# A change to a kernel

A Trainium2 kernel in Tile for eight cores. Each change is traced through the code before it is run; then its result is given, and at the end why.

## The inputs

From the reference program:

~~~python
kernel_name = 'mk_seq_preln_d1_jaxref_r4_715302'
~~~

The reference program's inputs, by name, type and shape, before any split over the cores:

~~~text
L0_attn_x: bfloat16 [2, 1024, 512]
L0_attn_Wr: bfloat16 [512, 512]
L0_attn_Wf: bfloat16 [512, 512]
L0_attn_Wc: bfloat16 [512, 512]
L0_attn_Wo: bfloat16 [512, 512]
L0_attn_ln_scale: bfloat16 [512]
L0_ffn_w_gate: bfloat16 [512, 8]
L0_ffn_w1: bfloat16 [8, 512, 2048]
L0_ffn_w2: bfloat16 [8, 2048, 512]
~~~

## The kernel

This version passes the check below.

~~~python
import numpy as np
import ml_dtypes
from concourse import mybir, bass
BF = mybir.dt.bfloat16
F32 = mybir.dt.float32
I32 = mybir.dt.int32
U32 = mybir.dt.uint32
ALU = mybir.AluOpType
ACT = mybir.ActivationFunctionType
AX = ("core_a", "core_b", "hbm")
GROUPS = [list(range(8))]
EPS = 1e-5
BIG = 8192.0
def input_shard_spec():
    return {
        "L0_attn_x": ("core_a", ("core_b", "hbm"), None),
        "L0_ffn_w1": (AX, None, None),
        "L0_ffn_w2": (AX, None, None),
    }
def _consts():
    p = np.arange(128)
    cb = np.zeros((128, 464), np.float32)
    cb[:, 0:128] = np.eye(128)
    cb[:, 128:256] = (p[:, None] < p[None, :])
    cb[:, 256:384] = p[None, :] - 128
    k = cb[:, 384:464].reshape(128, 16, 5)
    j = np.arange(16)[None, :]
    k[:, :, 0] = 2 * p[:, None] + j % 2
    k[:, :, 1] = j // 2
    k[:, :, 2] = p[:, None]
    k[:, :, 3] = j // 2 + 8 * (j % 2)
    k[:, :, 4] = 1.0
    cf = np.zeros((128, 24), np.float32)
    cf[:, 0:8] = np.arange(8)
    cf[:, 8:16] = 1.0
    cf[:, 8] = 0.0
    cf[:, 12] = 0.0
    cf[:, 17:24:2] = 1.0
    return cb.astype(ml_dtypes.bfloat16), cf
def kernel(tc, ins, outs):
    nc = tc.nc
    V, G, S, T = nc.vector, nc.gpsimd, nc.scalar, nc.tensor
    out = outs[0][:, :, :].rearrange("b s d -> (b s) d")
    x_in = ins["L0_attn_x"][:, :, :].rearrange("b (p t) d -> p (b t) d", p=128)
    cb_np, cf_np = _consts()
    cb_d = nc.inline_tensor(cb_np, name="cb_const")
    cf_d = nc.inline_tensor(cf_np, name="cf_const")
    def wv(n):
        return ins[n][:, :].rearrange("(k p) n -> p k n", p=128)
    with tc.sbuf_pool(name="sb", bufs=1) as P, tc.psum_pool(name="ps", bufs=1) as PS:
        def sb(shape, dt, name):
            return P.tile(shape, dt, name=name)
        cg = sb([128, 9, 8], F32, "cg")
        info = sb([128, 8, 2], F32, "info")
        xd = nc.dram_tensor("x2_all", [2048, 512], BF)
        xdv = xd[:, :].rearrange("(t r p) f -> t p r f", t=2, p=128)
        xg = [sb([128, 512], BF, f"xg{ct}") for ct in range(2)]
        stg = sb([128, 8, 6], F32, "stg")
        idxa = sb([128, 8, 2], I32, "idxa")
        fa = [sb([128, 8, 512], BF, f"fa{t}") for t in range(2)]
        xt = sb([128, 2, 512], BF, "xt")
        cb = sb([128, 464], BF, "cb")
        cf = sb([128, 24], F32, "cf")
        W = {n: sb([128, 4, 512], BF, "w_" + n) for n in ("Wf", "Wc", "Wr", "Wo")}
        lns = sb([128, 4], BF, "lns")
        wg = sb([128, 4, 8], BF, "wg")
        w1 = sb([128, 4, 2048], BF, "w1")
        w2 = sb([128, 16, 512], BF, "w2")
        nc.sync.dma_start(out=xt[:, 0], in_=x_in[:, 0])
        nc.scalar.dma_start(out=xt[:, 1], in_=x_in[:, 1])
        S.preload_act_table(ACT.Silu)
        nc.sync.dma_start(out=cb[:, 0:128], in_=cb_d[:, 0:128])
        nc.sync.dma_start(out=W["Wf"][:], in_=wv("L0_attn_Wf"))
        nc.sync.dma_start(out=cf[:], in_=cf_d[:, :])
        nc.sync.dma_start(out=wg[:], in_=ins["L0_ffn_w_gate"][:, :].rearrange("(k p) e -> p k e", p=128))
        nc.sync.dma_start(out=W["Wc"][:], in_=wv("L0_attn_Wc"))
        nc.sync.dma_start(out=lns[:], in_=ins["L0_attn_ln_scale"][:].rearrange("(k p) -> p k", p=128))
        nc.sync.dma_start(out=W["Wr"][:], in_=wv("L0_attn_Wr"))
        nc.sync.dma_start(out=W["Wo"][:], in_=wv("L0_attn_Wo"))
        nc.sync.dma_start(out=cb[:, 128:464], in_=cb_d[:, 128:464])
        w1v = ins["L0_ffn_w1"][0].rearrange("(k p) f -> p k f", p=128)
        for k in range(4):
            nc.sync.dma_start(out=w1[:, k, :], in_=w1v[:, k, :])
        ident = cb[:, 0:128]
        triu = cb[:, 128:256]
        iota_m = cb[:, 256:384]
        kst = cb[:, 384:464].rearrange("p (j c) -> p j c", j=16)
        ones_t = sb([128, 2, 128], BF, "ones_t")
        ones, ones512 = ones_t[:, 0], ones_t[:, 1]
        pid = nc.partition_id()
        wz = sb([128, 512], BF, "wz")
        V.memset(wz[:], 0.0)
        sm = PS.tile([128, 512], F32, name="sm")
        sm0, sm1 = sm[:, 0:160], sm[:, 160:320]
        dm = PS.tile([128, 512], F32, name="dm")
        def spin(n):
            for _ in range(n):
                T.matmul(dm[:], lhsT=wz[:, 0:128], rhs=wz[:], start=True, stop=True)
        spin(11)
        nh = sb([128, 1], F32, "nh")
        G.memset(nh[:], -0.5)
        G.memset(ones, 1.0)
        G.memset(ones512, 1.0 / 512)
        G.memset(cg[:, 0, :], 0.0)
        sc = sb([128, 33], F32, "sc")
        G.memset(sc[:, 0:1], 0.0)
        mex = sb([128, 9], BF, "mex")
        G.memset(mex[:, 0:1], 0.0)
        for ct in range(2):
            G.memset(xg[ct][:], 0.0)
        outs_all = [cg[:, 1:9, :], info[:], xd[:, :], stg[:], idxa[:], fa[0][:], fa[1][:]]
        with tc.collective(replica_groups=GROUPS, shared_outs=outs_all, sems=10) as cc, tc.manual_schedule():
            mv1 = sb([128, 2, 2], F32, "mv1")
            rs1 = sb([128, 2], F32, "rs1")
            ve1 = sb([128, 2], F32, "ve1")
            ve2 = sb([128, 2], F32, "ve2")
            sd1 = sb([128, 2], F32, "sd1")
            xn = sb([128, 2, 512], BF, "xn")
            xnT = sb([128, 4, 2, 128], BF, "xnT")
            def ln1_stats(t):
                st = sb([128, 6], F32, f"st_a{t}")
                V.bn_stats(out=st[:], in_=xt[:, t, :])
                V.bn_aggr(out=mv1[:, t, :], in_=st[:])
                V.tensor_scalar_add(ve1[:, t:t + 1], mv1[:, t, 1:2], EPS)
                G.tensor_tensor(out=rs1[:, t:t + 1], in0=ve1[:, t:t + 1], in1=nh[:], op=ALU.pow)
            def ln1_apply(t):
                V.tensor_scalar(out=xn[:, t, :], in0=xt[:, t, :], scalar1=mv1[:, t, 0:1],
                                scalar2=rs1[:, t:t + 1], op0=ALU.subtract, op1=ALU.mult)
                tp = PS.tile([128, 4, 128], BF, name="tp", tag="tp", bufs=2)
                for k in range(4):
                    T.transpose(tp[:, k, :], xn[:, t, k * 128:(k + 1) * 128], ident)
                return tp
            ln1_stats(0)
            ln1_stats(1)
            tp = ln1_apply(0)
            S.copy(xnT[:, :, 0, :], tp[:])
            tp = ln1_apply(1)
            V.tensor_copy(xnT[:, :, 1, :], tp[:])
            spin(1)
            V.scalar_tensor_tensor(out=sd1[:], in0=mv1[:, :, 1], scalar=EPS, in1=rs1[:], op0=ALU.add, op1=ALU.mult)
            pidf = sb([128, 1], F32, "pidf")
            V.tensor_copy(pidf[:], cf[:, 0:8][:, bass.ds(pid, 1)])
            m0 = sb([128, 1], F32, "m0")
            V.tensor_copy(m0[:], cf[:, 8:16][:, bass.ds(pid, 1)])
            om = sb([128, 1], F32, "om")
            V.tensor_copy(om[:], cf[:, 16:24][:, bass.ds(pid, 1)])
            def proj(n, half):
                ps = PS.tile([128, 2, 2, 128], F32, name="mm", tag="mm", bufs=4)
                for h in range(2):
                    m = half * 2 + h
                    for k in range(4):
                        T.matmul(ps[:, h], lhsT=W[n][:, k, m * 128:(m + 1) * 128],
                                 rhs=xnT[:, k], start=(k == 0), stop=(k == 3))
                return ps
            wgm = sb([128, 8], F32, "wgm")
            wgc = sb([128, 4, 8], F32, "wgc")
            wgh = sb([128, 2, 4, 8], BF, "wgh")
            f = sb([128, 4, 2, 128], F32, "f")
            c = sb([128, 4, 2, 128], F32, "c")
            r = sb([128, 4, 2, 128], F32, "r")
            HF = [slice(0, 2), slice(2, 4)]
            for hf in range(2):
                ps = proj("Wf", hf)
                S.activation(out=f[:, HF[hf]], in_=ps[:], func=ACT.Tanh, scale=0.5)
                V.tensor_scalar(out=f[:, HF[hf]], in0=f[:, HF[hf]], scalar1=0.5, scalar2=0.5, op0=ALU.mult, op1=ALU.add)
                V.tensor_scalar_mul(f[:, HF[hf], 0, 0], f[:, HF[hf], 0, 0], m0[:])
            for k in range(4):
                T.matmul(sm0[:, 0:8], lhsT=ones512, rhs=wg[:, k, :], start=(k == 0), stop=(k == 3))
            S.copy(wgm[:], sm0[:, 0:8])
            for k in range(4):
                V.tensor_tensor(out=wgc[:, k], in0=wg[:, k], in1=wgm[:], op=ALU.subtract)
            V.tensor_copy(wgh[:, 0], wgc[:])
            V.tensor_tensor(out=wgh[:, 1], in0=wgc[:], in1=wgh[:, 0], op=ALU.subtract)
            for hf in range(2):
                ps = proj("Wc", hf)
                S.activation(out=c[:, HF[hf]], in_=ps[:], func=ACT.Silu)
            psr = [proj("Wr", hf) for hf in range(2)]
            car = sb([128, 2, 4], F32, "car")
            Fa = [f[:].rearrange("p k t q -> p k q t")] + [sb([128, 4, 256 >> lv], F32, f"F{lv}")[:] for lv in range(1, 8)]
            Ca = [c[:].rearrange("p k t q -> p k q t")] + [sb([128, 4, 256 >> lv], F32, f"C{lv}")[:] for lv in range(1, 8)]
            Fa.append(car[:, 0, :].rearrange("p (k o) -> p k o", o=1))
            Ca.append(car[:, 1, :].rearrange("p (k o) -> p k o", o=1))
            Aa = [sb([128, 4, 256 >> lv], F32, f"A{lv}")[:] if lv else None for lv in range(9)]
            Ba = [sb([128, 4, 256 >> lv], F32, f"B{lv}")[:] if lv else None for lv in range(9)]
            F2m = sb([128, 4, 64], F32, "F2m")
            nb = sb([128, 4, 64], F32, "nb")
            nb1 = sb([128, 4, 64], F32, "nb1")
            ev = sb([128, 4, 128], F32, "ev")
            gm = sb([128, 4], F32, "gm")
            F1, C1 = Fa[1], Ca[1]
            def lr(a, lv, hf):
                a = a[lv - 1][:, HF[hf]]
                if lv == 1:
                    return a[:, :, :, 0], a[:, :, :, 1]
                return a[:, :, 0::2], a[:, :, 1::2]
            for hf in range(2):
                Fl, Fr = lr(Fa, 1, hf)
                G.tensor_tensor(out=F1[:, HF[hf]], in0=Fl, in1=Fr, op=ALU.mult)
            for lv in range(2, 9):
                if lv == 3:
                    G.tensor_tensor(out=Aa[1][:, HF[1]], in0=lr(Fa, 1, 1)[1], in1=lr(Ca, 1, 1)[0], op=ALU.mult)
                G.tensor_tensor(out=Fa[lv], in0=Fa[lv - 1][:, :, 0::2], in1=Fa[lv - 1][:, :, 1::2], op=ALU.mult)
            def tree_a(lv, hf, eng=V):
                eng.tensor_tensor(out=Aa[lv][:, HF[hf]], in0=lr(Fa, lv, hf)[1], in1=lr(Ca, lv, hf)[0], op=ALU.mult)
            def tree_b(lv, hf):
                V.scalar_tensor_tensor(out=Ba[lv][:, HF[hf]], in0=lr(Fa, lv, hf)[1], scalar=1.0, in1=lr(Ca, lv, hf)[1],
                                       op0=ALU.subtract, op1=ALU.mult)
            def tree_c(lv, hf):
                V.tensor_tensor(out=Ca[lv][:, HF[hf]], in0=Aa[lv][:, HF[hf]], in1=Ba[lv][:, HF[hf]], op=ALU.subtract)
            def fix(eng, lv):
                eng.tensor_tensor(out=Aa[lv], in0=Ca[lv], in1=Ca[lv - 1][:, :, 0::2], op=ALU.subtract)
                eng.tensor_tensor(out=Aa[lv], in0=Aa[lv], in1=Fa[lv], op=ALU.mult)
            def fix_add(eng, lv):
                st = 1 << (lv - 2)
                eng.tensor_tensor(out=nb[:, :, st - 1::st], in0=nb[:, :, st - 1::st], in1=Aa[lv], op=ALU.add)
            tree_a(1, 0)
            tree_b(1, 0)
            tree_c(1, 0)
            tree_b(1, 1)
            tree_a(2, 0)
            tree_b(2, 0)
            tree_c(1, 1)
            S.activation(out=F2m[:], in_=Fa[2], func=ACT.Copy, bias=-1.0)
            tree_c(2, 0)
            tree_a(2, 1)
            tree_b(2, 1)
            tree_a(3, 0)
            tree_c(2, 1)
            G.tensor_tensor(out=nb[:], in0=F2m[:], in1=Ca[2], op=ALU.mult)
            tree_b(3, 0)
            tree_a(3, 1)
            tree_b(3, 1)
            tree_c(3, 0)
            tree_c(3, 1)
            fix(G, 3)
            fix_add(G, 3)
            for lv in range(4, 9):
                tree_a(lv, 0)
                tree_b(lv, 0)
                tree_a(lv, 1)
                tree_b(lv, 1)
                tree_c(lv, 0)
                tree_c(lv, 1)
            fix(G, 4)
            inc = cc.remote_dma_broadcast_einops(cg[:, 1:9, :], car[:].rearrange("p a k -> p (a k)"), remote_sem=cc.sems[0],
                                                 repeat="R p f -> S p R f")
            cc.wait_inc(cc.sems[0], inc, acquire=[cg[:, 1:9, :]])
            fix_add(G, 4)
            for lv in (5, 6, 7, 8):
                fix(V, lv)
            V.scalar_tensor_tensor(out=ev[:], in0=f[:, :, 0], scalar=1.0, in1=c[:, :, 0], op0=ALU.subtract, op1=ALU.mult)
            G.tensor_scalar_sub(gm[:], car[:, 0, :], 1.0)
            G.tensor_tensor(out=gm[:], in0=gm[:], in1=car[:, 0, :], op=ALU.mult)
            G.tensor_scalar_mul(gm[:], gm[:], om[:])
            V.scalar_tensor_tensor(out=nb1[:], in0=F1[:, :, 0::2], scalar=1.0, in1=C1[:, :, 0::2], op0=ALU.subtract, op1=ALU.mult)
            for hf in range(2):
                S.activation(out=r[:, HF[hf]], in_=psr[hf][:], func=ACT.Silu)
            S.preload_act_table(ACT.Gelu_apprx_tanh)
            lnf = sb([128, 4], F32, "lnf")
            S.copy(lnf[:], lns[:])
            woT = sb([128, 4, 512], BF, "woT")
            for kc in range(4):
                tp = PS.tile([128, 4, 128], BF, name="tp", tag="tp", bufs=2)
                for kd in range(4):
                    T.transpose(tp[:, kd, :], W["Wo"][:, kc, kd * 128:(kd + 1) * 128], ident)
                S.copy(woT[:, :, kc * 128:(kc + 1) * 128], tp[:])
            for t in range(2):
                for i in range(8):
                    T.matmul(sm0[:, 64 + 8 * t:72 + 8 * t], lhsT=xnT[:, i % 4, t], rhs=wgh[:, i // 4, i % 4], start=(i == 0), stop=(i == 7))
            for kc in range(4):
                for i in range(8):
                    T.matmul(sm0[:, 32 + kc * 8:40 + kc * 8], lhsT=woT[:, i % 4, kc * 128:(kc + 1) * 128],
                             rhs=wgh[:, i // 4, i % 4], start=(i == 0), stop=(i == 7))
            lx = sb([128, 2, 8], F32, "lx")
            for t in range(2):
                S.activation(out=lx[:, t], in_=sm0[:, 64 + 8 * t:72 + 8 * t], func=ACT.Copy, scale=sd1[:, t:t + 1])
            wog = sb([128, 4, 8], F32, "wog")
            S.copy(wog[:].rearrange("p k e -> p (k e)"), sm0[:, 32:64])
            for k in range(4):
                S.activation(out=r[:, k], in_=r[:, k], func=ACT.Copy, scale=lnf[:, k:k + 1])
            wogh = sb([128, 2, 4, 8], BF, "wogh")
            S.copy(wogh[:, 0], wog[:])
            G.tensor_tensor(out=wogh[:, 1], in0=wog[:], in1=wogh[:, 0], op=ALU.subtract)
            cgv = cg[:, 1:9, :].rearrange("p r (a k) -> p a k r", a=2)
            U = sb([128, 4, 8], F32, "U")
            Fg = sb([128, 4, 8], F32, "Fg")
            V.tensor_copy(Fg[:], cgv[:, 0])
            V.scalar_tensor_tensor(out=U[:], in0=cgv[:, 0], scalar=1.0, in1=cgv[:, 1], op0=ALU.subtract, op1=ALU.mult)
            fix_add(V, 5)
            V.tensor_tensor_scan(out=sc[:, 1:33], data0=Fg[:].rearrange("p k r -> p (k r)"), data1=U[:].rearrange("p k r -> p (k r)"),
                                 initial=0.0, op0=ALU.mult, op1=ALU.subtract)
            fix_add(V, 6)
            hs = sb([128, 4, 129], F32, "hs")
            V.tensor_copy(hs[:, :, 0:1], sc[:, 0:32].rearrange("p (k r) -> p k r", k=4)[:, :, bass.ds(pid, 1)])
            fix_add(V, 7)
            fix_add(V, 8)
            pv = sb([128, 1, 8], F32, "pv")
            G.tensor_copy(pv[:], cg[:, bass.ds(pid, 1), :])
            dl = sb([128, 4], F32, "dl")
            G.tensor_tensor(out=dl[:], in0=car[:, 1, :], in1=pv[:, 0, 4:8], op=ALU.subtract)
            G.tensor_tensor(out=dl[:], in0=dl[:], in1=gm[:], op=ALU.mult)
            G.tensor_tensor(out=dl[:], in0=dl[:], in1=pv[:, 0, 0:4], op=ALU.mult)
            spin(14)
            V.tensor_copy(w2[:, 0, 0:1], hs[:, 0, 0:1])
            w2v = ins["L0_ffn_w2"][0].rearrange("(k p) f -> p k f", p=128)
            for k in range(4):
                nc.sync.dma_start(out=w2[:, 4 * k:4 * k + 4, :], in_=w2v[:, 4 * k:4 * k + 4, :])
            g = [sb([128, 4, 128], BF, f"g{t}") for t in range(2)]
            hsq = [sb([128, 4, 128], BF, f"hsq{t}") for t in range(2)]
            he = sb([128, 4, 128], F32, "he")
            for k in (2, 3, 0, 1):
                V.tensor_tensor_scan(out=hs[:, k, 2::2], data0=Fa[2][:, k], data1=nb[:, k],
                                     initial=hs[:, k, 0:1], op0=ALU.mult, op1=ALU.subtract)
            V.tensor_tensor(out=hs[:, :, 1::2], in0=F1[:, :, 0::2], in1=hs[:, :, 0:128:2], op=ALU.mult)
            V.tensor_tensor(out=hs[:, :, 128], in0=hs[:, :, 128], in1=dl[:], op=ALU.add)
            V.tensor_tensor(out=hs[:, :, 1::2], in0=hs[:, :, 1::2], in1=nb1[:], op=ALU.subtract)
            yps = [PS.tile([128, 512], F32, name="mm", tag="mm", bufs=4) for _ in range(2)]
            for k in (2, 3):
                G.tensor_tensor(out=he[:, k], in0=f[:, k, 0], in1=hs[:, k, 0:128], op=ALU.mult)
                G.tensor_tensor(out=he[:, k], in0=he[:, k], in1=ev[:, k], op=ALU.subtract)
            V.tensor_tensor(out=g[1][:], in0=hs[:, :, 1:129], in1=r[:, :, 1], op=ALU.mult)
            S.activation(out=hsq[1][:], in_=hs[:, :, 1:129], func=ACT.Square)
            V.tensor_tensor(out=he[:, 0:2], in0=f[:, 0:2, 0], in1=hs[:, 0:2, 0:128], op=ALU.mult)
            V.tensor_tensor(out=he[:, 0:2], in0=he[:, 0:2], in1=ev[:, 0:2], op=ALU.subtract)
            S.activation(out=hsq[0][:], in_=he[:], func=ACT.Square)
            smt = [PS.tile([128, 256], F32, name="tp", tag="tp", bufs=2) for _ in range(2)]
            def y_(t):
                for k in range(4):
                    T.matmul(sm1[:, 64 + t:65 + t], lhsT=hsq[t][:, k], rhs=ones[:, 0:1], start=(k == 0), stop=(k == 3))
                for k in range(4):
                    T.matmul(yps[t][:], lhsT=g[t][:, k], rhs=W["Wo"][:, k, :], start=(k == 0), stop=(k == 3))
                for i in range(8):
                    T.matmul(smt[t][:, 0:8], lhsT=g[t][:, i % 4], rhs=wogh[:, i // 4, i % 4], start=(i == 0), stop=(i == 7))
            vh = sb([128, 2], F32, "vh")
            rh = sb([128, 2], F32, "rh")
            mv2 = sb([128, 2, 2], F32, "mv2")
            rs2 = sb([128, 2], F32, "rs2")
            L = sb([128, 2, 8], F32, "L")
            lmax = sb([128, 2, 8], F32, "lmax")
            lidx = sb([128, 2, 8], U32, "lidx")
            idxf = sb([128, 2], F32, "idxf")
            pay = [sb([128, 512], BF, f"pay{t}") for t in range(2)]
            def rh_(t):
                V.tensor_scalar(out=vh[:, t:t + 1], in0=sm1[:, 64 + t:65 + t], scalar1=1.0 / 512, scalar2=EPS, op0=ALU.mult, op1=ALU.add)
                G.tensor_tensor(out=rh[:, t:t + 1], in0=vh[:, t:t + 1], in1=nh[:], op=ALU.pow)
            def x2_(t, d):
                ds_ = slice(256 * d, 256 * d + 256)
                V.scalar_tensor_tensor(out=pay[t][:, ds_], in0=yps[t][:, ds_], scalar=rh[:, t:t + 1], in1=xt[:, t, ds_], op0=ALU.mult, op1=ALU.add)
            pinc = [0, 0]
            def send(t, d):
                ds_ = slice(256 * d, 256 * d + 256)
                sem = cc.sems[1 + t]
                i_ = cc.remote_dma_broadcast_einops(xdv[t][:, :, ds_], pay[t][:, ds_], remote_sem=sem, repeat="R p f -> S p R f")
                pinc[t] += i_
                if d:
                    cc.wait_inc(sem, pinc[t], acquire=[xd[t * 1024:t * 1024 + 1024, :]])
            def route():
                for t in (1, 0):
                    V.scalar_tensor_tensor(out=L[:, t, :], in0=smt[t][:, 0:8], scalar=rh[:, t:t + 1], in1=lx[:, t, :], op0=ALU.mult, op1=ALU.add)
                for t in (1, 0):
                    V.max(out=lmax[:, t, :], in_=L[:, t, :])
                for t in (1, 0):
                    V.max_index(out=lidx[:, t, :], in_max=lmax[:, t, :], in_values=L[:, t, :])
                V.tensor_copy(idxf[:], lidx[:, :, 0])
            y_(1)
            rh_(1)
            V.tensor_tensor(out=g[0][:], in0=he[:], in1=r[:, :, 0], op=ALU.mult)
            y_(0)
            rh_(0)
            x2_(1, 0)
            send(1, 0)
            x2_(1, 1)
            route()
            inc = cc.remote_dma_broadcast_einops(info[:], idxf[:], remote_sem=cc.sems[3], repeat="R p f -> S p R f")
            cc.wait_inc(cc.sems[3], inc, acquire=[info[:]])
            send(1, 1)
            x2_(0, 0)
            send(0, 0)
            x2_(0, 1)
            send(0, 1)
            for t in range(2):
                st = sb([128, 6], F32, f"st_b{t}")
                V.bn_stats(out=st[:], in_=pay[t][:])
                V.bn_aggr(out=mv2[:, t, :], in_=st[:])
            V.tensor_scalar_add(ve2[:], mv2[:, :, 1], EPS)
            for t in range(2):
                G.tensor_tensor(out=rs2[:, t:t + 1], in0=ve2[:, t:t + 1], in1=nh[:], op=ALU.pow)
            nm = sb([128, 16], F32, "nm")
            V.tensor_scalar(out=nm[:], in0=info[:].rearrange("p r t -> p (r t)"), scalar1=pidf[:], scalar2=-1.0, op0=ALU.is_equal, op1=ALU.mult)
            nmv = nm[:].rearrange("p (r t) -> p r t", t=2)
            mpf = sb([128, 8], F32, "mpf")
            mpb = sb([128, 8], BF, "mpb")
            V.tensor_tensor(out=mpf[:], in0=nmv[:, :, 0], in1=nmv[:, :, 1], op=ALU.add)
            V.tensor_copy(mpb[:], mpf[:])
            V.tensor_tensor_scan(out=mex[:, 1:9], data0=mpf[:], data1=mpf[:], initial=0.0, op0=ALU.add, op1=ALU.bypass)
            T.matmul(sm0[:, 128:136], lhsT=triu, rhs=mpb[:], start=True, stop=False)
            T.matmul(sm0[:, 128:136], lhsT=ones, rhs=mex[:, 0:8], start=False, stop=True)
            q = sb([128, 16], F32, "q")
            qv = q[:].rearrange("p (r t) -> p r t", t=2)
            V.tensor_copy(qv[:, :, 0], sm0[:, 128:136])
            V.tensor_tensor(out=qv[:, :, 1], in0=qv[:, :, 0], in1=nmv[:, :, 0], op=ALU.add)
            V.scalar_tensor_tensor(out=q[:], in0=q[:], scalar=256.0, in1=nm[:], op0=ALU.add, op1=ALU.mult)
            cz = sb([128, 2, 16], F32, "cz")
            V.tensor_scalar(out=cz[:, 0], in0=q[:], scalar1=-128.0, scalar2=None, op0=ALU.is_lt)
            V.scalar_tensor_tensor(out=q[:], in0=cz[:, 0], scalar=128.0, in1=q[:], op0=ALU.mult, op1=ALU.add)
            G.tensor_scalar(out=cz[:, 1], in0=cz[:, 0], scalar1=-1.0, scalar2=1.0, op0=ALU.mult, op1=ALU.add)
            ids = sb([128, 16, 2, 5], BF, "ids")
            for ct in range(2):
                G.tensor_tensor(out=ids[:, :, ct], in0=kst, in1=cz[:, ct].unsqueeze(2).to_broadcast([128, 16, 5]), op=ALU.mult)
            H = sb([128, 16, 128], BF, "H")
            for j in range(16):
                V.tensor_scalar(out=H[:, j], in0=iota_m, scalar1=q[:, j:j + 1], scalar2=None, op0=ALU.is_equal)
            for j in range(16):
                T.matmul(sm0[:, 80:90], lhsT=H[:, j], rhs=ids[:, j].rearrange("p a b -> p (a b)"), start=(j == 0), stop=(j == 15))
            spin(9)
            sl = sb([128, 2, 5], F32, "sl")
            tk = sb([128, 2, 2], F32, "tk")
            tv = sb([128, 2], F32, "tv")
            tki = sb([128, 2, 2], I32, "tki")
            V.tensor_copy(sl[:], sm0[:, 80:90].rearrange("p (a b) -> p a b", a=2))
            V.tensor_scalar(out=tv[:], in0=sl[:, :, 4], scalar1=-BIG, scalar2=BIG, op0=ALU.mult, op1=ALU.add)
            V.scalar_tensor_tensor(out=tk[:, 1], in0=sl[:, :, 3], scalar=128.0, in1=sl[:, :, 2], op0=ALU.mult, op1=ALU.add)
            V.scalar_tensor_tensor(out=tk[:, 0], in0=sl[:, :, 1], scalar=256.0, in1=sl[:, :, 0], op0=ALU.mult, op1=ALU.add)
            V.tensor_tensor(out=tki[:, 1], in0=tk[:, 1], in1=tv[:], op=ALU.add)
            V.tensor_tensor(out=tki[:, 0], in0=tk[:, 0], in1=tv[:], op=ALU.add)
            for ct in range(2):
                G.indirect_dma_start(out=xg[ct][:], out_offset=None, in_=xd[:, :],
                                     in_offset=bass.IndirectOffsetOnAxis(ap=tki[:, 1, ct:ct + 1], axis=0),
                                     bounds_check=2047, oob_is_err=False)
            so = sb([128, 2, 3], F32, "so")
            zt = sb([128, 2, 8], F32, "zt")
            zd = sb([128, 2, 8], F32, "zd")
            for t in range(2):
                V.tensor_scalar(out=zt[:, t, :], in0=L[:, t, :], scalar1=lmax[:, t, 0:1], scalar2=rs2[:, t:t + 1],
                                op0=ALU.subtract, op1=ALU.mult)
            S.activation(out=zt[:], in_=zt[:], func=ACT.Tanh, scale=0.5)
            V.tensor_copy(so[:, :, 1], rs2[:])
            V.scalar_tensor_tensor(out=so[:, :, 2], in0=mv2[:, :, 0], scalar=-1.0, in1=rs2[:], op0=ALU.mult, op1=ALU.mult)
            V.tensor_scalar(out=zd[:], in0=zt[:], scalar1=-1.0, scalar2=1.0, op0=ALU.mult, op1=ALU.add)
            V.reciprocal(zd[:], zd[:])
            V.scalar_tensor_tensor(out=zt[:], in0=zt[:], scalar=1.0, in1=zd[:], op0=ALU.add, op1=ALU.mult)
            V.tensor_reduce(out=so[:, :, 0], in_=zt[:], axis=mybir.AxisListType.X, op=ALU.add)
            V.reciprocal(so[:, :, 0], so[:, :, 0])
            inc = cc.remote_dma_broadcast_einops(stg[:], so[:].rearrange("p t a -> p (t a)"), remote_sem=cc.sems[4], repeat="R p f -> S p R f")
            cc.wait_inc(cc.sems[4], inc, acquire=[stg[:]])
            inc = cc.remote_dma_broadcast_einops(idxa[:], tki[:, 0], remote_sem=cc.sems[5], repeat="R p f -> S p R f")
            cc.wait_inc(cc.sems[5], inc, acquire=[idxa[:]])
            rc = sb([128, 16, 3], F32, "rc")
            ri = sb([128, 16, 2, 2, 3], BF, "ri")
            stv = stg[:].rearrange("p r (t a) -> p (r t) a", t=2)
            for ct in range(2):
                V.tensor_tensor(out=rc[:], in0=stv, in1=cz[:, ct].unsqueeze(2).to_broadcast([128, 16, 3]), op=ALU.mult)
                V.tensor_copy(ri[:, :, ct, 0], rc[:])
                V.tensor_tensor(out=ri[:, :, ct, 1], in0=rc[:], in1=ri[:, :, ct, 0], op=ALU.subtract)
            for j in range(16):
                T.matmul(sm0[:, 96:108], lhsT=H[:, j], rhs=ri[:, j].rearrange("p a b c -> p (a b c)"), start=(j == 0), stop=(j == 15))
            g2 = sb([128, 2, 2, 3], F32, "g2")
            gsm = sb([128, 2, 3], F32, "gsm")
            V.tensor_copy(g2[:].rearrange("p a b c -> p (a b c)"), sm0[:, 96:108])
            V.tensor_tensor(out=gsm[:], in0=g2[:, :, 0], in1=g2[:, :, 1], op=ALU.add)
            dT = sb([128, 2, 4, 128], BF, "dT")
            xl = sb([128, 2, 512], BF, "xl")
            def rows(ct):
                V.tensor_scalar(out=xl[:, ct], in0=xg[ct][:], scalar1=gsm[:, ct, 1:2], scalar2=gsm[:, ct, 2:3], op0=ALU.mult, op1=ALU.add)
                tp = PS.tile([128, 4, 128], BF, name="tp", tag="tp", bufs=2)
                for d in range(4):
                    T.transpose(tp[:, d, :], xl[:, ct, d * 128:(d + 1) * 128], ident)
                V.tensor_copy(dT[:, ct], tp[:])
            rows(0)
            S.copy(wz[:, 0:1], dT[:, 0, 0, 0:1])
            ov = out.rearrange("(r p t) d -> t r p d", p=128, t=2)
            for t in range(2):
                for a in range(0, 8, 4):
                    S.dma_start(out=ov[t, a:a + 4], in_=xd[t * 1024 + a * 128:t * 1024 + a * 128 + 512, :].rearrange("(r p) d -> r p d", p=128))
            hT = sb([128, 16, 256], BF, "hT")
            scat = []
            def scatter(ct, e):
                s_ = G.indirect_dma_start(out=out, out_offset=bass.IndirectOffsetOnAxis(ap=idxa[:, e, ct:ct + 1], axis=0),
                                          in_=fa[ct][:, e, :], in_offset=None, bounds_check=2047, oob_is_err=False)
                for o in scat:
                    tc.declare_no_dep(s_.ins, o.ins, reason="scatters write disjoint rows")
                scat.append(s_)
            for ct in range(2):
                cs = slice(ct * 128, (ct + 1) * 128)
                for q in range(4):
                    hp = PS.tile([128, 4, 128], F32, name="mm", tag="mm", bufs=4)
                    for i in range(4):
                        fc = q * 4 + i
                        for k in range(4):
                            T.matmul(hp[:, i, :], lhsT=w1[:, k, fc * 128:(fc + 1) * 128], rhs=dT[:, ct, k],
                                     start=(k == 0), stop=(k == 3))
                    S.activation(out=hT[:, q * 4:q * 4 + 4, cs], in_=hp[:], func=ACT.Gelu_apprx_tanh)
                    if ct == 0 and q == 1:
                        rows(1)
                fin = sb([128, 512], BF, f"fin{ct}")
                inc = 0
                for n in range(4):
                    ns = slice(n * 128, (n + 1) * 128)
                    yp = PS.tile([128, 128], F32, name="mm", tag="mm", bufs=4)
                    for fc in range(16):
                        T.matmul(yp[:], lhsT=hT[:, fc, cs], rhs=w2[:, fc, ns], start=(fc == 0), stop=(fc == 15))
                    V.scalar_tensor_tensor(out=fin[:, ns], in0=yp[:], scalar=gsm[:, ct, 0:1], in1=xg[ct][:, ns], op0=ALU.mult, op1=ALU.add)
                    inc += cc.remote_dma_broadcast_einops(fa[ct][:, :, ns], fin[:, ns], remote_sem=cc.sems[6 + ct], repeat="R p f -> S p R f")
                    if ct:
                        scatter(0, 4 + n)
                cc.wait_inc(cc.sems[6 + ct], inc, acquire=[fa[ct][:]])
                for e in range(8 if ct else 4):
                    scatter(ct, e)
~~~

## The check

Each version is built for the chip and then run in the instruction-level simulator with its race detector on. The run must end, and the outputs must be finite and agree with the reference within bounds. A version can fail by a data race, a semaphore race, a deadlock, NaN or inf, wrong values, a read of memory that it has not written, or a refusal by the build. The simulator fills memory that was never written with NaN and refuses most reads of bytes that still belong to an earlier tile. Tile gives a tile its slot at its first write; tiles of one tag take their slots in the order in which the code first writes them, while other ready work may be reordered; a deadlock over slots is found when the kernel is built.

## Change 1, to the kernel above

~~~diff
--- before.py
+++ after.py
@@ -1,6 +1,12 @@
 import numpy as np
 import ml_dtypes
 from concourse import mybir, bass
+from concourse.libnrt import (
+    TRN2_NUM_CORES_PER_NODE,
+    PhysicalAddress,
+    get_dma_mask_from_physical,
+    logical_to_physical_core_id,
+)
 BF = mybir.dt.bfloat16
 F32 = mybir.dt.float32
 I32 = mybir.dt.int32
@@ -37,6 +43,10 @@
     cf[:, 12] = 0.0
     cf[:, 17:24:2] = 1.0
     return cb.astype(ml_dtypes.bfloat16), cf
+NODE = TRN2_NUM_CORES_PER_NODE
+def _routes(slot):
+    phys = [logical_to_physical_core_id(lg, slot, trn_type="TRN2") for lg in range(NODE)]
+    return tuple((p, phys[lg - lg % 8], get_dma_mask_from_physical(p, phys[lg - lg % 8])) for lg, p in enumerate(phys))
 def kernel(tc, ins, outs):
     nc = tc.nc
     V, G, S, T = nc.vector, nc.gpsimd, nc.scalar, nc.tensor
@@ -54,6 +64,8 @@
         info = sb([128, 8, 2], F32, "info")
         xd = nc.dram_tensor("x2_all", [2048, 512], BF)
         xdv = xd[:, :].rearrange("(t r p) f -> t p r f", t=2, p=128)
+        x2a = [sb([128, 8, 512], BF, f"x2a{t}") for t in range(2)]
+        tie = sb([128, 2], BF, "tie")
         xg = [sb([128, 512], BF, f"xg{ct}") for ct in range(2)]
         stg = sb([128, 8, 6], F32, "stg")
         idxa = sb([128, 8, 2], I32, "idxa")
@@ -81,6 +93,8 @@
         w1v = ins["L0_ffn_w1"][0].rearrange("(k p) f -> p k f", p=128)
         for k in range(4):
             nc.sync.dma_start(out=w1[:, k, :], in_=w1v[:, k, :])
+        w2v = ins["L0_ffn_w2"][0].rearrange("(k p) f -> p k f", p=128)
+        nc.sync.dma_start(out=w2[:, 0:4, :], in_=w2v[:, 0:4, :])
         ident = cb[:, 0:128]
         triu = cb[:, 128:256]
         iota_m = cb[:, 256:384]
@@ -99,6 +113,8 @@
         spin(11)
         nh = sb([128, 1], F32, "nh")
         G.memset(nh[:], -0.5)
+        neg1 = sb([128, 2, 8], F32, "neg1")
+        G.memset(neg1[:], -1.0)
         G.memset(ones, 1.0)
         G.memset(ones512, 1.0 / 512)
         G.memset(cg[:, 0, :], 0.0)
@@ -108,7 +124,7 @@
         G.memset(mex[:, 0:1], 0.0)
         for ct in range(2):
             G.memset(xg[ct][:], 0.0)
-        outs_all = [cg[:, 1:9, :], info[:], xd[:, :], stg[:], idxa[:], fa[0][:], fa[1][:]]
+        outs_all = [cg[:, 1:9, :], info[:], xd[:, :], x2a[0][:], x2a[1][:], stg[:], idxa[:], fa[0][:], fa[1][:]]
         with tc.collective(replica_groups=GROUPS, shared_outs=outs_all, sems=10) as cc, tc.manual_schedule():
             mv1 = sb([128, 2, 2], F32, "mv1")
             rs1 = sb([128, 2], F32, "rs1")
@@ -159,22 +175,19 @@
             c = sb([128, 4, 2, 128], F32, "c")
             r = sb([128, 4, 2, 128], F32, "r")
             HF = [slice(0, 2), slice(2, 4)]
-            for hf in range(2):
+            def f_(hf):
                 ps = proj("Wf", hf)
                 S.activation(out=f[:, HF[hf]], in_=ps[:], func=ACT.Tanh, scale=0.5)
-                V.tensor_scalar(out=f[:, HF[hf]], in0=f[:, HF[hf]], scalar1=0.5, scalar2=0.5, op0=ALU.mult, op1=ALU.add)
+                if hf == 0:
+                    V.tensor_scalar(out=f[:, HF[hf]], in0=f[:, HF[hf]], scalar1=0.5, scalar2=0.5, op0=ALU.mult, op1=ALU.add)
+                else:
+                    S.activation(out=f[:, HF[hf]], in_=f[:, HF[hf]], func=ACT.Copy, scale=0.5, bias=0.5)
                 V.tensor_scalar_mul(f[:, HF[hf], 0, 0], f[:, HF[hf], 0, 0], m0[:])
-            for k in range(4):
-                T.matmul(sm0[:, 0:8], lhsT=ones512, rhs=wg[:, k, :], start=(k == 0), stop=(k == 3))
-            S.copy(wgm[:], sm0[:, 0:8])
-            for k in range(4):
-                V.tensor_tensor(out=wgc[:, k], in0=wg[:, k], in1=wgm[:], op=ALU.subtract)
-            V.tensor_copy(wgh[:, 0], wgc[:])
-            V.tensor_tensor(out=wgh[:, 1], in0=wgc[:], in1=wgh[:, 0], op=ALU.subtract)
-            for hf in range(2):
+            def c_(hf):
                 ps = proj("Wc", hf)
                 S.activation(out=c[:, HF[hf]], in_=ps[:], func=ACT.Silu)
-            psr = [proj("Wr", hf) for hf in range(2)]
+            f_(0)
+            c_(0)
             car = sb([128, 2, 4], F32, "car")
             Fa = [f[:].rearrange("p k t q -> p k q t")] + [sb([128, 4, 256 >> lv], F32, f"F{lv}")[:] for lv in range(1, 8)]
             Ca = [c[:].rearrange("p k t q -> p k q t")] + [sb([128, 4, 256 >> lv], F32, f"C{lv}")[:] for lv in range(1, 8)]
@@ -185,6 +198,8 @@
             F2m = sb([128, 4, 64], F32, "F2m")
             nb = sb([128, 4, 64], F32, "nb")
             nb1 = sb([128, 4, 64], F32, "nb1")
+            F1m = sb([128, 4, 64], F32, "F1m")
+            fem = sb([128, 4, 128], F32, "fem")
             ev = sb([128, 4, 128], F32, "ev")
             gm = sb([128, 4], F32, "gm")
             F1, C1 = Fa[1], Ca[1]
@@ -193,13 +208,6 @@
                 if lv == 1:
                     return a[:, :, :, 0], a[:, :, :, 1]
                 return a[:, :, 0::2], a[:, :, 1::2]
-            for hf in range(2):
-                Fl, Fr = lr(Fa, 1, hf)
-                G.tensor_tensor(out=F1[:, HF[hf]], in0=Fl, in1=Fr, op=ALU.mult)
-            for lv in range(2, 9):
-                if lv == 3:
-                    G.tensor_tensor(out=Aa[1][:, HF[1]], in0=lr(Fa, 1, 1)[1], in1=lr(Ca, 1, 1)[0], op=ALU.mult)
-                G.tensor_tensor(out=Fa[lv], in0=Fa[lv - 1][:, :, 0::2], in1=Fa[lv - 1][:, :, 1::2], op=ALU.mult)
             def tree_a(lv, hf, eng=V):
                 eng.tensor_tensor(out=Aa[lv][:, HF[hf]], in0=lr(Fa, lv, hf)[1], in1=lr(Ca, lv, hf)[0], op=ALU.mult)
             def tree_b(lv, hf):
@@ -213,48 +221,77 @@
             def fix_add(eng, lv):
                 st = 1 << (lv - 2)
                 eng.tensor_tensor(out=nb[:, :, st - 1::st], in0=nb[:, :, st - 1::st], in1=Aa[lv], op=ALU.add)
+            def tree_f(lv, hf):
+                Fl, Fr = lr(Fa, lv, hf)
+                G.tensor_tensor(out=Fa[lv][:, HF[hf]], in0=Fl, in1=Fr, op=ALU.mult)
+            tree_f(1, 0)
+            tree_f(2, 0)
             tree_a(1, 0)
             tree_b(1, 0)
             tree_c(1, 0)
-            tree_b(1, 1)
+            f_(1)
+            tree_f(1, 1)
+            tree_f(2, 1)
+            for lv in range(3, 9):
+                G.tensor_tensor(out=Fa[lv], in0=Fa[lv - 1][:, :, 0::2], in1=Fa[lv - 1][:, :, 1::2], op=ALU.mult)
             tree_a(2, 0)
             tree_b(2, 0)
+            tree_c(2, 0)
+            c_(1)
+            S.activation(out=F2m[:], in_=Fa[2], func=ACT.Copy, bias=-1.0)
+            S.activation(out=F1m[:], in_=F1[:, :, 0::2], func=ACT.Copy, bias=-1.0)
+            tree_a(1, 1)
+            tree_b(1, 1)
+            tree_a(3, 0)
             tree_c(1, 1)
-            S.activation(out=F2m[:], in_=Fa[2], func=ACT.Copy, bias=-1.0)
-            tree_c(2, 0)
+            tree_b(3, 0)
             tree_a(2, 1)
             tree_b(2, 1)
-            tree_a(3, 0)
+            tree_c(3, 0)
             tree_c(2, 1)
-            G.tensor_tensor(out=nb[:], in0=F2m[:], in1=Ca[2], op=ALU.mult)
-            tree_b(3, 0)
+            tree_a(4, 0)
+            tree_b(4, 0)
             tree_a(3, 1)
             tree_b(3, 1)
-            tree_c(3, 0)
+            G.tensor_tensor(out=nb[:], in0=F2m[:], in1=Ca[2], op=ALU.mult)
+            tree_c(4, 0)
             tree_c(3, 1)
+            psr = [proj("Wr", hf) for hf in range(2)]
+            for k in range(4):
+                T.matmul(sm0[:, 0:8], lhsT=ones512, rhs=wg[:, k, :], start=(k == 0), stop=(k == 3))
             fix(G, 3)
             fix_add(G, 3)
             for lv in range(4, 9):
-                tree_a(lv, 0)
-                tree_b(lv, 0)
+                if lv > 4:
+                    tree_a(lv, 0)
+                    tree_b(lv, 0)
                 tree_a(lv, 1)
                 tree_b(lv, 1)
-                tree_c(lv, 0)
+                if lv > 4:
+                    tree_c(lv, 0)
                 tree_c(lv, 1)
+            V.tensor_copy(w2[:, 4:16:4, 0], car[:, 1, 0:3])
+            for k in range(1, 4):
+                nc.sync.dma_start(out=w2[:, 4 * k:4 * k + 4, :], in_=w2v[:, 4 * k:4 * k + 4, :])
             fix(G, 4)
             inc = cc.remote_dma_broadcast_einops(cg[:, 1:9, :], car[:].rearrange("p a k -> p (a k)"), remote_sem=cc.sems[0],
                                                  repeat="R p f -> S p R f")
             cc.wait_inc(cc.sems[0], inc, acquire=[cg[:, 1:9, :]])
             fix_add(G, 4)
+            for k in range(4):
+                V.tensor_tensor(out=wgc[:, k], in0=wg[:, k], in1=wgm[:], op=ALU.subtract)
+            V.tensor_copy(wgh[:, 0], wgc[:])
+            V.tensor_tensor(out=wgh[:, 1], in0=wgc[:], in1=wgh[:, 0], op=ALU.subtract)
             for lv in (5, 6, 7, 8):
                 fix(V, lv)
-            V.scalar_tensor_tensor(out=ev[:], in0=f[:, :, 0], scalar=1.0, in1=c[:, :, 0], op0=ALU.subtract, op1=ALU.mult)
             G.tensor_scalar_sub(gm[:], car[:, 0, :], 1.0)
             G.tensor_tensor(out=gm[:], in0=gm[:], in1=car[:, 0, :], op=ALU.mult)
             G.tensor_scalar_mul(gm[:], gm[:], om[:])
-            V.scalar_tensor_tensor(out=nb1[:], in0=F1[:, :, 0::2], scalar=1.0, in1=C1[:, :, 0::2], op0=ALU.subtract, op1=ALU.mult)
+            G.tensor_tensor(out=nb1[:], in0=F1m[:], in1=C1[:, :, 0::2], op=ALU.mult)
             for hf in range(2):
                 S.activation(out=r[:, HF[hf]], in_=psr[hf][:], func=ACT.Silu)
+            S.activation(out=fem[:], in_=f[:, :, 0], func=ACT.Copy, bias=-1.0)
+            S.copy(wgm[:], sm0[:, 0:8])
             S.preload_act_table(ACT.Gelu_apprx_tanh)
             lnf = sb([128, 4], F32, "lnf")
             S.copy(lnf[:], lns[:])
@@ -300,11 +337,8 @@
             G.tensor_tensor(out=dl[:], in0=car[:, 1, :], in1=pv[:, 0, 4:8], op=ALU.subtract)
             G.tensor_tensor(out=dl[:], in0=dl[:], in1=gm[:], op=ALU.mult)
             G.tensor_tensor(out=dl[:], in0=dl[:], in1=pv[:, 0, 0:4], op=ALU.mult)
+            G.tensor_tensor(out=ev[:], in0=fem[:], in1=c[:, :, 0], op=ALU.mult)
             spin(14)
-            V.tensor_copy(w2[:, 0, 0:1], hs[:, 0, 0:1])
-            w2v = ins["L0_ffn_w2"][0].rearrange("(k p) f -> p k f", p=128)
-            for k in range(4):
-                nc.sync.dma_start(out=w2[:, 4 * k:4 * k + 4, :], in_=w2v[:, 4 * k:4 * k + 4, :])
             g = [sb([128, 4, 128], BF, f"g{t}") for t in range(2)]
             hsq = [sb([128, 4, 128], BF, f"hsq{t}") for t in range(2)]
             he = sb([128, 4, 128], F32, "he")
@@ -346,6 +380,10 @@
             def x2_(t, d):
                 ds_ = slice(256 * d, 256 * d + 256)
                 V.scalar_tensor_tensor(out=pay[t][:, ds_], in0=yps[t][:, ds_], scalar=rh[:, t:t + 1], in1=xt[:, t, ds_], op0=ALU.mult, op1=ALU.add)
+            same = _routes(0) == _routes(1)
+            def arms(engines):
+                for arm in tc.SwitchCoreId(engines, n=NODE if same else 4 * NODE):
+                    yield arm, _routes(arm.node_id_4 & 1), arm.logical % NODE
             pinc = [0, 0]
             def send(t, d):
                 ds_ = slice(256 * d, 256 * d + 256)
@@ -378,6 +416,14 @@
             send(0, 0)
             x2_(0, 1)
             send(0, 1)
+            for arm, routes, lg in arms([mybir.EngineType.Pool]):
+                if lg % 8:
+                    src_ph, dst_ph, mask = routes[lg]
+                    assert src_ph == arm.pa.phys and src_ph // 8 == dst_ph // 8
+                    pa = PhysicalAddress.from_phys(dst_ph)
+                    for t in range(2):
+                        cc.remote_dma(x2a[t][:, lg % 8, :], pay[t][:], remote_sem=cc.sems[8], pid=pa.pnc, routing_id=pa.rid,
+                                      dma_engine_mask=mask)
             for t in range(2):
                 st = sb([128, 6], F32, f"st_b{t}")
                 V.bn_stats(out=st[:], in_=pay[t][:])
@@ -385,6 +431,24 @@
             V.tensor_scalar_add(ve2[:], mv2[:, :, 1], EPS)
             for t in range(2):
                 G.tensor_tensor(out=rs2[:, t:t + 1], in0=ve2[:, t:t + 1], in1=nh[:], op=ALU.pow)
+            so = sb([128, 2, 3], F32, "so")
+            zt = sb([128, 2, 8], F32, "zt")
+            zd = sb([128, 2, 8], F32, "zd")
+            for t in range(2):
+                G.tensor_scalar(out=zt[:, t, :], in0=L[:, t, :], scalar1=lmax[:, t, 0:1], scalar2=rs2[:, t:t + 1],
+                                op0=ALU.subtract, op1=ALU.mult)
+            S.activation(out=zt[:], in_=zt[:], func=ACT.Tanh, scale=0.5)
+            G.tensor_copy(so[:, :, 1], rs2[:])
+            G.tensor_tensor(out=so[:, :, 2], in0=mv2[:, :, 0], in1=rs2[:], op=ALU.mult)
+            G.tensor_scalar(out=zd[:], in0=zt[:], scalar1=-1.0, scalar2=1.0, op0=ALU.mult, op1=ALU.add)
+            G.tensor_scalar_add(zt[:], zt[:], 1.0)
+            G.tensor_tensor(out=zd[:], in0=zd[:], in1=neg1[:], op=ALU.pow)
+            G.tensor_tensor(out=zt[:], in0=zt[:], in1=zd[:], op=ALU.mult)
+            for w in (4, 2, 1):
+                G.tensor_tensor(out=zt[:, :, 0:w], in0=zt[:, :, 0:w], in1=zt[:, :, w:2 * w], op=ALU.add)
+            G.tensor_tensor(out=so[:, :, 0], in0=zt[:, :, 0], in1=neg1[:, :, 0], op=ALU.pow)
+            inc = cc.remote_dma_broadcast_einops(stg[:], so[:].rearrange("p t a -> p (t a)"), remote_sem=cc.sems[4], repeat="R p f -> S p R f")
+            cc.wait_inc(cc.sems[4], inc, acquire=[stg[:]])
             nm = sb([128, 16], F32, "nm")
             V.tensor_scalar(out=nm[:], in0=info[:].rearrange("p r t -> p (r t)"), scalar1=pidf[:], scalar2=-1.0, op0=ALU.is_equal, op1=ALU.mult)
             nmv = nm[:].rearrange("p (r t) -> p r t", t=2)
@@ -408,8 +472,11 @@
             for ct in range(2):
                 G.tensor_tensor(out=ids[:, :, ct], in0=kst, in1=cz[:, ct].unsqueeze(2).to_broadcast([128, 16, 5]), op=ALU.mult)
             H = sb([128, 16, 128], BF, "H")
-            for j in range(16):
-                V.tensor_scalar(out=H[:, j], in0=iota_m, scalar1=q[:, j:j + 1], scalar2=None, op0=ALU.is_equal)
+            qb = sb([128, 16], BF, "qb")
+            V.tensor_copy(qb[:], q[:])
+            for j in range(0, 16, 8):
+                V.tensor_tensor(out=H[:, j:j + 8], in0=iota_m.unsqueeze(1).to_broadcast([128, 8, 128]),
+                                in1=qb[:, j:j + 8].unsqueeze(2).to_broadcast([128, 8, 128]), op=ALU.is_equal)
             for j in range(16):
                 T.matmul(sm0[:, 80:90], lhsT=H[:, j], rhs=ids[:, j].rearrange("p a b -> p (a b)"), start=(j == 0), stop=(j == 15))
             spin(9)
@@ -427,22 +494,6 @@
                 G.indirect_dma_start(out=xg[ct][:], out_offset=None, in_=xd[:, :],
                                      in_offset=bass.IndirectOffsetOnAxis(ap=tki[:, 1, ct:ct + 1], axis=0),
                                      bounds_check=2047, oob_is_err=False)
-            so = sb([128, 2, 3], F32, "so")
-            zt = sb([128, 2, 8], F32, "zt")
-            zd = sb([128, 2, 8], F32, "zd")
-            for t in range(2):
-                V.tensor_scalar(out=zt[:, t, :], in0=L[:, t, :], scalar1=lmax[:, t, 0:1], scalar2=rs2[:, t:t + 1],
-                                op0=ALU.subtract, op1=ALU.mult)
-            S.activation(out=zt[:], in_=zt[:], func=ACT.Tanh, scale=0.5)
-            V.tensor_copy(so[:, :, 1], rs2[:])
-            V.scalar_tensor_tensor(out=so[:, :, 2], in0=mv2[:, :, 0], scalar=-1.0, in1=rs2[:], op0=ALU.mult, op1=ALU.mult)
-            V.tensor_scalar(out=zd[:], in0=zt[:], scalar1=-1.0, scalar2=1.0, op0=ALU.mult, op1=ALU.add)
-            V.reciprocal(zd[:], zd[:])
-            V.scalar_tensor_tensor(out=zt[:], in0=zt[:], scalar=1.0, in1=zd[:], op0=ALU.add, op1=ALU.mult)
-            V.tensor_reduce(out=so[:, :, 0], in_=zt[:], axis=mybir.AxisListType.X, op=ALU.add)
-            V.reciprocal(so[:, :, 0], so[:, :, 0])
-            inc = cc.remote_dma_broadcast_einops(stg[:], so[:].rearrange("p t a -> p (t a)"), remote_sem=cc.sems[4], repeat="R p f -> S p R f")
-            cc.wait_inc(cc.sems[4], inc, acquire=[stg[:]])
             inc = cc.remote_dma_broadcast_einops(idxa[:], tki[:, 0], remote_sem=cc.sems[5], repeat="R p f -> S p R f")
             cc.wait_inc(cc.sems[5], inc, acquire=[idxa[:]])
             rc = sb([128, 16, 3], F32, "rc")
@@ -461,17 +512,22 @@
             dT = sb([128, 2, 4, 128], BF, "dT")
             xl = sb([128, 2, 512], BF, "xl")
             def rows(ct):
-                V.tensor_scalar(out=xl[:, ct], in0=xg[ct][:], scalar1=gsm[:, ct, 1:2], scalar2=gsm[:, ct, 2:3], op0=ALU.mult, op1=ALU.add)
+                V.tensor_scalar(out=xl[:, ct], in0=xg[ct][:], scalar1=gsm[:, ct, 1:2], scalar2=gsm[:, ct, 2:3], op0=ALU.mult, op1=ALU.subtract)
                 tp = PS.tile([128, 4, 128], BF, name="tp", tag="tp", bufs=2)
                 for d in range(4):
                     T.transpose(tp[:, d, :], xl[:, ct, d * 128:(d + 1) * 128], ident)
                 V.tensor_copy(dT[:, ct], tp[:])
             rows(0)
-            S.copy(wz[:, 0:1], dT[:, 0, 0, 0:1])
-            ov = out.rearrange("(r p t) d -> t r p d", p=128, t=2)
-            for t in range(2):
-                for a in range(0, 8, 4):
-                    S.dma_start(out=ov[t, a:a + 4], in_=xd[t * 1024 + a * 128:t * 1024 + a * 128 + 512, :].rearrange("(r p) d -> r p d", p=128))
+            ov = out.rearrange("(r p t) d -> t p r d", p=128, t=2)
+            for arm, routes, lg in arms([mybir.EngineType.Pool, mybir.EngineType.SP]):
+                if lg % 8 == 0:
+                    total = 2 * sum(bin(routes[lg + e][2]).count("1") for e in range(1, 8))
+                    cc.wait_inc(cc.sems[8], total, acquire=[x2a[0][:, 1:8], x2a[1][:, 1:8]])
+                    nc.sync.dma_start(out=tie[:], in_=xg[1][:, 0:2])
+                    for t in range(2):
+                        nc.sync.dma_start(out=ov[t, :, 0], in_=pay[t][:])
+                        for a, b in ((1, 4), (4, 8)):
+                            nc.sync.dma_start(out=ov[t, :, a:b], in_=x2a[t][:, a:b])
             hT = sb([128, 16, 256], BF, "hT")
             scat = []
             def scatter(ct, e):
~~~

### Trace

1. The hunks in order.
 - Imports and `_routes(slot)`: host-side tuples of (source, destination, mask) per core.
 - New SBUF tiles `x2a[0..1]` [128,8,512] BF (8 KiB per partition each), `tie`, `neg1`, `F1m`, `fem`, `qb`.
 - `w2[:, 0:4]` is loaded at the start; `w2` slices 1 to 3 are loaded after the tree, behind `V.tensor_copy(w2[:, 4:16:4, 0], car[:, 1, 0:3])`.
 - `outs_all` gains `x2a`.
 - Projections become `f_(hf)` and `c_(hf)`, issued f0, c0, f1, c1, then `Wr` (tag "mm", 4 slots).
 - The `wgm` block is split: matmuls into `sm0[:, 0:8]`, the `wgc`/`wgh` subtractions, and `S.copy(wgm...)` land in three places.
 - F-tree per half on GpSimd; `nb1` and `ev` move to GpSimd through `F1m` and `fem`.
 - Per-core arms send `pay` to the group leader on `cc.sems[8]`.
 - The gate statistics `so` move up and to GpSimd, with the sign of `so[:, :, 2]` flipped.
 - `H` is built by two broadcast compares against `qb`.
 - The base output copy is done by the leader only, out of `x2a` and `pay`.

2. Projections and "mm" slots. The allocations run f0, c0, f1, c1 in slots 0 to 3, then Wr0 and Wr1. Does Wr0 wait on something behind it? It needs f0's slot, whose reader is the Tanh in `f_(0)`, traced earlier. Wr1 needs c0's, read by the Silu in `c_(0)`. `yps` then takes the f1 and c1 slots, also read earlier. No cycle closes here.

3. F-tree. `tree_f(1,0)` reads `f[:, 0:2]` after `f_(0)` has written it, including the `m0` multiply on column 0. `tree_f(2,0)` reads `F1[:, 0:2]`. Halves 1 follow `f_(1)`. Levels 3 to 8 read whole `Fa[lv-1]`, both halves written. `tree_a(3,0)` needs `Fa[2]` and `Ca[2]` half 0: `tree_c(2,0)` precedes it. `tree_a(4,0)` needs `Ca[3]` half 0 from `tree_c(3,0)`, which precedes it. `nb` reads `Ca[2]` after both `tree_c(2,0)` and `tree_c(2,1)`. At lv=4 the loop does half 1 only, since half 0 is complete; lv=5 reads both. At lv=8, `car` is fully written. The tree closes on these lines.

4. `F1m`, `fem`. `F1m` is written on ScalarE right after `F2m`, both F1 halves ready, and read later by `nb1`. `fem` is written after the `r` activations and read by `G.tensor_tensor(out=ev[:], in0=fem[:]...)` after `dl`. Signs: (F1-1)·C1 and (f-1)·c, same as before. Each write precedes its read in the text.

5. The `wgm` chain. Who writes `wgm` before its first read? The old block was matmul, `S.copy(wgm[:], sm0[:, 0:8])`, then `V.tensor_tensor(out=wgc[:, k], in0=wg[:, k], in1=wgm[:], ...)`; it is removed whole. In the new text the matmuls come after `psr`. Next, after `fix_add(G, 4)`, comes `for k in range(4): V.tensor_tensor(out=wgc[:, k], in0=wg[:, k], in1=wgm[:], op=ALU.subtract)`. Only then come `fix(V, 5..8)`, the `gm` lines, `nb1`, the `r` activations, `fem`, and finally `S.copy(wgm[:], sm0[:, 0:8])`.

6. Could another line have filled `wgm`? Its declaration `wgm = sb([128, 8], F32, "wgm")` allocates only; no memset names it, and no earlier copy survives. Dependencies are taken from the traced order, so the subtraction at k=0 has no producer to wait for, and the later `S.copy` becomes a write after a read: ScalarE must wait for VectorE, not the reverse. With that dependency no schedule can put the copy first. At k=0, 1, 2 and 3 alike, all 8 columns of `wgm` are unwritten. The tile does not even have its slot yet, as the slot comes at the first write. This is a read of memory never written, and its result would flow into `wgh`, then `lx`, `wogh`, the logits.

7. `w2` loads. `w2[:, 0:4]` comes on the sync queue at the start; the V copy touches chunks 4, 8 and 12 column 0, three elements from `car[:, 1, 0:3]`, and the loads overwrite these after the tracked dependency. Closed.

8. Gate statistics. `so2` is now +mean·rs2 and `rows` uses `op1=ALU.subtract`, giving x·rs2 − mean·rs2: consistent. zt=tanh, zd=1−tanh, powered to −1, times 1+tanh, folded by 4, 2, 1, inverted by `neg1`. `L`, `lmax`, `rs2` and `mv2` are SBUF, so GpSimd may read them; the Trainium skill's PSUM page bars it only from PSUM.

9. `H` in BF. Selected tokens have q = −256+rank, then +128 if below −128; the useful values −128 to −1 are integers exact in bf16. Rank 256 gives 0 and larger ranks are positive; `iota_m` ends at −1, so rounding makes no match. Unselected tokens give 0. Closed.

10. Sends to the leader. Cores 1 to 7 write `x2a[t][:, lg % 8, :]`, t=0 and 1; the leader waits for 2·(sum of mask bits) over e=1..7 and acquires slices 1 to 8, then writes row group 0 from `pay`. Both tiles of 7 senders are covered. How much one `remote_dma` adds per mask bit is not printed. `sems=10` covers index 8. The leader-only base rows rest on which core's output is compared, also not printed.

11. Weighing. The only certain fault is step 6, reached early, before the logits and the leader transfer, and on every schedule. A tile read ahead of its first write could be stopped while building or in simulation; the printed rules name it as a read of memory not written, ahead of any NaN that might travel onward. The forecast is that this version fails on the read of `wgm`.

Verdict before the run: it reads memory that it has not written, or goes out of bounds (chance of passing: 3 in 100).

### Result

The version read memory that it had not written, or went out of bounds.

~~~text
concourse.bass_interp.WorkerFailure: Worker process crashed during simulation: 1 (exit code 1), 2 (exit code 1), 3 (exit code 1), 4 (exit code 1), 5 (exit code 1), 6 (exit code 1), 7 (exit code 1), 8 (exit code 1)
Worker 1 raised RuntimeError: Attempt to read data for sbuf tensor wgm_219 (id: 46) accessed memory that's uninitialized
(The other workers' errors are in this exception's `raised`, and on stderr.)
~~~

## Trying a fix

Steps 5 and 6 found this fault. The tensor wgm_219 (id: 46) in Worker 1's message is `wgm`, read by the moved `wgc` subtractions ahead of `S.copy(wgm[:], sm0[:, 0:8])`. The repair writes it straight after its matmuls and leaves the subtractions where the change put them.

~~~diff
--- before.py
+++ after.py
@@ -260,4 +260,5 @@
             for k in range(4):
                 T.matmul(sm0[:, 0:8], lhsT=ones512, rhs=wg[:, k, :], start=(k == 0), stop=(k == 3))
+            S.copy(wgm[:], sm0[:, 0:8])
             fix(G, 3)
             fix_add(G, 3)
@@ -292,5 +293,4 @@
                 S.activation(out=r[:, HF[hf]], in_=psr[hf][:], func=ACT.Silu)
             S.activation(out=fem[:], in_=f[:, :, 0], func=ACT.Copy, bias=-1.0)
-            S.copy(wgm[:], sm0[:, 0:8])
             S.preload_act_table(ACT.Gelu_apprx_tanh)
             lnf = sb([128, 4], F32, "lnf")
~~~

The copy now has its four matmuls before it and the first `wgc` subtraction after it, so all 8 columns are written. It waits only on TensorE, whose `Wr` slots are freed by earlier reads, so no cycle arises, and no tile is added. The remaining risk is a second fault that this one hid: the count on `cc.sems[8]`, the arms of the leader transfer, or base rows written by the leader alone. A pass is more likely than not. Chance of passing: 77 in 100.

The patched version passed the check.

The pass confirms that writing `wgm` ahead of its first read closes the fault, and that no second one stops this check; the patched version was not run on a chip. It cures the fault and keeps every other moved line. It gives up only the late place of the copy, which now stands before the `r` activations on ScalarE. Moving the `wgc` and `wgh` lines below the late copy would also put the write first.

## Why change 1 failed

The rule is the code's traced order: Tile draws each dependency from it, so a read with no earlier write has no producer to wait for. In the passing kernel `S.copy(wgm[:], sm0[:, 0:8])` and the subtractions stood in one block, copy first, which made the read wait.

The fault would reach a chip's values too (not run): whatever the bytes held would be subtracted from `wg`, enter `wgh`, and through it `lx`, `wogh` and the router logits.

The trace in hindsight. The forecast was right, and for the right cause: steps 5 and 6 decided it, by listing the lines that name `wgm` and finding the copy last.

Step 10 is false in "acquires slices 1 to 8": `x2a[0][:, 1:8]` covers indices 1 to 7, seven slices for seven senders. Its "the leader waits" is loose as well: `cc.wait_inc` only announces the count, and later accesses to the acquired `x2a` slices are held for it, so the count does not hold the copy out of `pay[0]`, which stands ahead of them.

Step 10 left open how much one `remote_dma` adds per mask bit, and which core's output is compared. The failing run settles neither, since it stopped at `wgm`. The pass of the patched version shows that the announced total and the leader-only base rows get through this check, as the patch leaves those lines alone.

To carry over. When a block of producer and consumer lines is split and its parts are moved to different places in a Tile kernel, check for each moved read that the write whose value it needs still precedes it in the traced text.
